# A change to a kernel

A Trainium2 kernel in raw Bass. Each change is traced through the code before it is run; then its result is given, and at the end why.

## The inputs

From the reference program:

~~~python
kernel_name = 'mk_macaron_d2_jaxref_r8_4740b2'
~~~

The reference program's inputs, by name, type and shape:

~~~text
L0_attn_x: float32 [1, 2048, 128]
L0_attn_time_decay: float32 [1, 1, 128]
L0_attn_time_first: float32 [1, 1, 128]
L0_attn_time_mix_k: float32 [1, 1, 128]
L0_attn_time_mix_v: float32 [1, 1, 128]
L0_attn_time_mix_r: float32 [1, 1, 128]
L0_attn_Wk: float32 [128, 128]
L0_attn_Wv: float32 [128, 128]
L0_attn_Wr: float32 [128, 128]
L0_attn_Wo: float32 [128, 128]
L0_ffn_router_w: float32 [128, 8]
L0_ffn_router_b: float32 [8]
L0_ffn_w1: float32 [8, 128, 512]
L0_ffn_b1: float32 [8, 512]
L0_ffn_w2: float32 [8, 512, 128]
L0_ffn_b2: float32 [8, 128]
L1_attn_gamma: float32 [128]
L1_attn_w_qkv: float32 [128, 3072]
L1_attn_w_out: float32 [1024, 128]
L1_ffn_w_gate: int32 [384, 128]
L1_ffn_w_up: int32 [384, 128]
L1_ffn_w_down: int32 [128, 384]
~~~

## The kernel

This version passes the check below. Parts that the changes do not touch are left out, as marked.

~~~python
import concourse.bass as bass
from concourse import mybir
from concourse.alu_op_type import AluOpType as ALU
from contextlib import ExitStack
fp32 = mybir.dt.float32
fp32r = mybir.dt.float32r
int32 = mybir.dt.int32
ACT = mybir.ActivationFunctionType
AX = mybir.AxisListType
ds = bass.ds
C = 128
T = 2048
CH = 512
NC = T // CH
NT = T // 128
TPC = CH // 128
# ... lines 17 to 19 left out
HEADS, DH = 16, 64
# ... lines 21 to 27 left out
SCORE_SCALE = DH ** -0.5
NO_STATE = -1e38
EXCLUDE = -3.0e38
# ... lines 31 to 43 stand in the diff
COPY_GROUP = 2
ACC = GROUPS // 2
# ... lines 46 to 62 stand in the diff
NORMS = ((0, 0), (0, 1), (0, 2), (1, 0), (0, 3), (1, 1), (2, 0), (1, 2), (2, 1), (1, 3), (2, 2), (2, 3))
ROUTE_AT = (-18, 0, 22, 60, 98, 136, 174, 193)
# ... lines 65 to 76 left out
def macaron_kernel(nc, a, out, g_scratch, l_scratch, r_scratch):
    ctx = ExitStack()
    with ctx:
        def sb(name, shape, dt=fp32, where=ctx):
            return where.enter_context(nc.sbuf_tensor(name, shape, dt))
        def sem(name):
            return ctx.enter_context(nc.semaphore(name))
# ... lines 84 to 87 left out
        ident = sb("ident", [128, 128])
# ... lines 89 to 137 left out
        two = ExitStack()
# ... lines 139 to 141 left out
        qb = [sb(f"qb{i}", [DH + 1, T], fp32r, two) for i in range(2)]
# ... lines 143 to 150 left out
        wv_raw = sb("wv_raw", [C, 2 * DH], where=two)
        wv_hl = sb("wv_hl", [C, 2, 2 * DH], fp32r, two)
        v_raw = sb("v_raw", [128, NT, 2 * DH], where=two)
# ... lines 154 to 160 stand in the diff
        l_col = sb("l_col", [128, 2, TPC], where=two)
        qk_low2 = sb("qk_low2", [C, CH], where=two)
        r_col = sb("r_col", [128, 2, TPC], where=two)
# ... lines 164 to 167 left out
        o_raw = xn[:, 0:2 * CH].rearrange("p (a n) -> p a n", a=2)
        r_bc = xn[:, 2 * CH:3 * CH]
# ... lines 170 to 177 left out
        ps = ctx.enter_context(nc.psum_tensor("ps", [128, 8, CH], fp32))
# ... lines 179 to 187 left out
        x_ready = sem("x_ready")
# ... lines 189 to 208 left out
        wv_loaded, wo_loaded = sem("wv_loaded"), sem("wo_loaded")
        qkw_hi, qkw_lo, vw_hi, vw_lo = sem("qkw_hi"), sem("qkw_lo"), sem("vw_hi"), sem("vw_lo")
        v_ps, v_out, v_hi, v_lo = sem("v_ps"), sem("v_out"), sem("v_hi"), sem("v_lo")
# ... lines 212 to 215 left out
        m_ready, mt_ps, mt_done, m_loaded = sem("m_ready"), sem("mt_ps"), sem("mt_done"), sem("m_loaded")
        st_ps, raw_done, ph_done, pl_done, pv_done = (
            sem("st_ps"), sem("raw_done"), sem("ph_done"), sem("pl_done"), sem("pv_done"))
        s_ps, s_max = sem("s_ps"), sem("s_max")
        half_sum, all_sum, l_ps, l_done, o_done = (
            sem("half_sum"), sem("all_sum"), sem("l_ps"), sem("l_done"), sem("o_done"))
# ... lines 222 to 228 stand in the diff
            return ds(c * CH, CH)
        def sums_bank(c):
            return 6 + c % 2
        def spare_bank(c):
            return 6 + (c + 1) % 2
        def chunk_of(head, c):
            return NC * head + c
        def before(head, c, by):
            c -= by
            while c < 0:
                head, c = head - 1, c + NC
            return head, c
        def exists(head):
            return not isinstance(head, int) or head >= 0
        def wait_hi_moved(eng, head, par, n):
            eng.wait_ge(hi_moved[par], 16 * MOVES_HI * (2 * (head - (2 if par == 0 else par)) + n + 1))
        def wait_lo_moved(eng, head, par, n):
            eng.wait_ge(lo_moved[par][n % 2], 16 * MOVES_LO * (head - (2 if par == 0 else par) + n // 2 + 1))
        def wait_first_moved(eng, n):
            eng.wait_ge(first_moved[n], 16 * 4)
        def slots(g):
# ... lines 250 to 279 stand in the diff
            elif k == 2:
# ... lines 281 to 288 stand in the diff
            return sum((k == 1) == rwkv for k, _ in NORMS[:i])
        CONST = 3 + E + 2
        L1_CONST = 5
        @block.sync
        def _(sp):
            def load_x(c):
                sp.dma_start(x[:, chunk(c)], a["xT"][:, chunk(c)]).then_inc(x_loaded[c], 16)
# ... lines 296 to 327 left out
            for j in range(2 * NC):
                sp.wait_ge(gt_done, j + 1)
                rows = g_scratch[j // NC, :, chunk(j % NC)]
                sp.dma_start(rows, g_t[:, :]).then_inc(g_stored, 16)
                sp.wait_ge(g_stored, 16 * (j + 1))
                for e in range(E):
                    if j > 0:
                        sp.wait_ge(y_gate, E * (j - 1) + e + 1)
                    sp.dma_start(g_bc[:, e, :], g_scratch[j // NC, e:e + 1, chunk(j % NC)].to_broadcast([128, CH])).then_inc(g_loaded[e], 16)
            sp.wait_ge(y_add, 2 * E * NC)
            sp.dma_start(wgu_i, a["w_gate_upT"]).then_inc(l1_loaded, 16)
# ... lines 339 to 346 stand in the diff
            def load_sums(head, c):
                sp.wait_ge(l_stored, 16 * (chunk_of(head, c) + 1))
                sp.dma_start(l_col[:, c % 2, :], l_scratch[ds(head, 1), chunk(c)].rearrange("a (p t) -> (a p) t", p=128)).then_inc(l_loaded, 16)
            def store_inverse(head, c):
                sp.wait_ge(r_ready, chunk_of(head, c) + 1)
                sp.dma_start(r_scratch[ds(head, 1), chunk(c)].rearrange("a (p t) -> (a p) t", p=128), r_col[:, c % 2, :]).then_inc(r_stored, 16)
            def load_inverse(head, c):
                sp.wait_ge(r_stored, 16 * (chunk_of(head, c) + 1))
                sp.dma_start(r_bc, r_scratch[ds(head, 1), chunk(c)].to_broadcast([128, CH])).then_inc(r_loaded, 16)
            def move_high(head, par, n, hi):
                sp.wait_ge(hi_done, chunk_of(head, n) + 1)
                cols = chunk(n)
# ... lines 359 to 361 left out
            def move_low(head, par, n, lo):
                sp.wait_ge(lo_done, chunk_of(head, n) + 1)
                cols = chunk(n)
# ... lines 365 to 372 left out
            def load_o(head, par):
                for rows in (slice(0, DH), slice(DH, 128)):
                    sp.dma_start(w_o[par][rows, :], a["w_out"][ds(head * DH, DH), :]).then_inc(wo_loaded, 16)
            def window(pair, par, project, late_project, qk_after, v_after):
                head = 2 * pair + par
                last = isinstance(head, int) and head == HEADS - 1
                for c in range(NC):
                    scaled, summed = before(head, c, 2), before(head, c, 1)
# ... lines 381 to 394 stand in the diff
                            load_qk(head + 3)
# ... lines 396 to 398 left out
                        if not (isinstance(head, int) and head == 0):
                            sp.wait_ge(out_ps, NC * head)
                        load_o(head + 1, 1 - par)
# ... lines 402 to 412 stand in the diff
            load_qk(0)
# ... lines 414 to 417 left out
            for n in range(NC):
                cols = chunk(n)
# ... lines 420 to 424 left out
                sp.dma_start(ka[0][0:DH, cols].bitcast(fp32), lo[DH:128, :]).then_inc(first_moved[n], 16)
            for n in range(NC):
                cols = chunk(n)
                hi, lo = low_half[:, cols], high_half[:, cols]
                for dst, src in ((kb[0][0:DH, cols], hi[DH:128, :]), (qb[0][0:DH, cols], lo[0:DH, :])):
                    sp.dma_start(dst.bitcast(fp32), src).then_inc(rest_moved, 16)
# ... lines 431 to 441 stand in the diff
                window(pair, 0, True, True, True, False)
                window(pair, 1, True, True, True, True)
            window(PAIRS - 2, 0, True, True, True, False)
# ... lines 445 to 452 stand in the diff
        def _(pool):
            nc.gpsimd.memset(ident[:, :], 0.0).then_inc(const_step, 1)
# ... lines 455 to 475 left out
            def low_x(t):
                for j, base in enumerate(ROUTE_AT):
                    if t - base == R_LOW:
                        cols = chunk(j % NC)
# ... lines 480 to 482 left out
            def add_expert(n):
                cols = chunk(n // E % NC)
# ... lines 485 to 526 left out
            def quant_ffn(k):
                for c in range(NC):
                    at = k * NC + c
                    for ht in range(HT1):
                        pool.wait_ge(f_hi, at * HT1 + ht + 1)
                        pool.wait_ge(f_down, PRIME + at)
                        nc.gpsimd.tensor_tensor(f_l[:, ht, :], f_hid[:, ht, :], f_h[:, ht, :].bitcast(fp32),
                                                ALU.subtract).then_inc(f_lo, 1)
# ... lines 535 to 553 left out
            def scale(head, c):
                k = chunk_of(head, c)
                pool.wait_ge(r_loaded, 16 * (k + 1))
                pool.wait_ge(o_done, k + 1)
                nc.gpsimd.tensor_tensor(o_raw[:, c % 2, :], o_raw[:, c % 2, :], r_bc, ALU.mult).then_inc(o_scaled, 1)
            def window(pair, par, project):
                head = 2 * pair + par
                last = isinstance(head, int) and head == HEADS - 1
                for c in range(NC):
                    for g in range(GROUPS):
# ... lines 564 to 570 stand in the diff
                        if (c, g) == (1, 1) and project:
# ... lines 572 to 574 left out
            def attention():
# ... lines 576 to 581 left out
                for pair in range(1, PAIRS - 1):
                    window(pair, 0, True)
# ... lines 584 to 589 stand in the diff
        @block.tensor
        def _(pe):
            mm = nc.tensor.matmul
# ... lines 593 to 676 left out
            def first_product(t):
# ... lines 678 to 687 left out
                cols = slice(ht * 128, ht * 128 + 128)
# ... lines 689 to 700 left out
            def mixtures():
                pe.wait_ge(const_ready, CONST)
                pe.wait_ge(b1_loaded, 16)
                mm(ps[0:UNITS, 5, 0:128], b1[:, :], ident[:, :], start=True, stop=True).then_inc(b1_ps, 1)
                for t in range(-HEAD_START, TICKS + TAIL):
                    if 0 <= t < TICKS:
                        first_product(t)
                    if 0 <= t - LAG < TICKS:
# ... lines 709 to 715 stand in the diff
                        pe.wait_ge(f_prod, PRIME + max((k * NC + c - 1) * HT1 + ht + 1, 0))
                        for g in range(2):
                            w = wgu[:, g, ht * 128:ht * 128 + 128]
                            mm(ps[:, 2 * ht + g, :], w, x_h[:, chunk(c)], start=True, stop=False)
# ... lines 720 to 726 stand in the diff
                        last = mm(ps[:, 6 + c % 2, :], wd[:, ht, :], f_l[:, ht, :], start=False, stop=(ht == HT1 - 1))
                    last.then_inc(f_down, 1)
                pe.wait_ge(dequantised, 2)
                gate_and_up(0)
                for c in range(1, NC):
                    gate_and_up(c)
                    down(c - 1)
                down(NC - 1)
# ... lines 735 to 746 left out
            def score_pair(head, par, q, first_bank=4):
                it, half = PAIR_AT[q]
                if q == PAIR_AT.index((0, half)) and head == 0:
                    for n in (2 * half, 2 * half + 1):
                        wait_first_moved(pe, n)
                elif q == PAIR_AT.index((0, half)):
# ... lines 753 to 773 stand in the diff
                for j in range(2):
# ... lines 775 to 779 left out
            def values(head, par, c, g):
# ... lines 781 to 785 left out
                bank = sums_bank(c)
# ... lines 787 to 794 left out
            def column_sums(head, c, bank):
                pe.wait_ge(all_sum, PIECES * (chunk_of(head, c) + 1))
                mm(ps[0:1, bank, :], inv_c[:, 0:1], l_sum[:, :], start=True, stop=True).then_inc(l_ps, 1)
            def project_out(head, par, c, bank):
                k = chunk_of(head, c)
                if c == 0:
                    pe.wait_ge(wo_loaded, 32 * (head + 1))
                pe.wait_ge(o_scaled, k + 1)
                mm(ps[:, bank, :], w_o[par][:, :], o_raw[:, c % 2, :], start=True, stop=True).then_inc(out_ps, 1)
# ... lines 804 to 810 stand in the diff
                    pe.wait_ge(out_add, k - 1)
                elif kind == "v":
                    pe.wait_ge(v_out, V_STEPS * (pair + 1) + n + 1)
                elif kind == "qk":
                    pe.wait_ge(hi_done, NC * (head + 2) + n + 1)
                    pe.wait_ge(lo_done, NC * (head + 2) + n + 1)
# ... lines 817 to 834 stand in the diff
                            if late_project:
# ... lines 836 to 850 stand in the diff
                        project_qk(1 - par, NC - 1, spare)
                    spare = spare_bank(c)
                    for i, (at, kind, n) in enumerate(plan):
                        if at != g:
                            continue
                        if i == 0:
                            if exists(before(head, c, 1)[0]):
                                pe.wait_ge(o_done, chunk_of(head, c))
                        else:
# ... lines 860 to 866 stand in the diff
                            project_out(scaled[0], par if c >= 2 else 1 - par, scaled[1], spare)
                        elif kind == "v":
                            if n == 0:
                                pe.wait_ge(vw_lo, pair + 2)
                            project_v(n, spare)
                        elif kind == "qk":
# ... lines 873 to 901 stand in the diff
            def attention():
                pe.wait_ge(xl_done, NC * 4)
                pe.wait_ge(l1_const, L1_CONST)
# ... lines 905 to 912 stand in the diff
                            pe.wait_ge(qkw_lo, 2)
# ... lines 914 to 916 left out
                    elif NC < q <= 2 * NC:
                        b = q - NC - 1
                        if b == 0:
                            pe.wait_ge(vw_lo, 1)
# ... lines 921 to 934 stand in the diff
                    window(pair, 0, True, True, True)
                    window(pair, 1, True, True, True)
                window(PAIRS - 1, 0, True, False, True)
# ... lines 938 to 952 stand in the diff
            def layer_norm(k):
                for c in range(NC):
                    act.wait_ge(ln_cen, NC * k + c + 1)
                    af(late_sqr[:, chunk(c)], late_cen[:, chunk(c)], ACT.Square).then_inc(ln_sq, 1)
                for c in range(NC):
                    act.wait_ge(ln_var, NC * k + c + 1)
                    af(ln_s[:, TPC * c:TPC * c + TPC], ps[:, 4 + c, 0:TPC], ACT.Sqrt, bias=eps[:, 0:1]).then_inc(ln_std, 1)
# ... lines 960 to 1035 left out
            def quant_ffn(k):
                high_parts(2 * k + 2)
                for c in range(NC):
                    at = k * NC + c
                    for ht in range(HT1):
                        act.wait_ge(f_ps, at * HT1 + ht + 1)
                        af(f_sig[:, ht, :], ps[:, 2 * ht, :], ACT.Sigmoid, scale=QUANT_SCALE).then_inc(f_sigmoid, 1)
                    for ht in range(HT1):
                        act.wait_ge(f_prod, PRIME + at * HT1 + ht + 1)
                        act.wait_ge(f_down, PRIME + at)
                        af(f_h[:, ht, :], f_hid[:, ht, :], ACT.Copy).then_inc(f_hi, 1)
# ... lines 1047 to 1061 left out
            def copy_v(pair, b, bank):
# ... lines 1063 to 1065 left out
                af(v_raw[:, TPC * b:TPC * b + TPC, :].rearrange("p t d -> p (t d)"), ps[:, bank, :], ACT.Copy).then_inc(v_out, 1)
            def high_v(pair, head, par):
                act.wait_ge(v_out, V_STEPS * (pair + 1))
                if par == 1 or not (isinstance(head, int) and head == 0):
                    act.wait_ge(pv_done, GROUPS * NC * (head - 1))
                af(v_hl[:, par, :, 0:DH], v_raw[:, :, par * DH:par * DH + DH], ACT.Copy).then_inc(v_hi, 1)
            def turn_maxima(head, part, bank):
# ... lines 1073 to 1080 stand in the diff
                if not (isinstance(k, int) and k == 0):
                    act.wait_ge(l_stored, 16 * k)
                af(l_row[:, :], ps[0:1, bank, :], ACT.Copy).then_inc(l_done, 1)
# ... lines 1084 to 1092 stand in the diff
                n = GROUPS * chunk_of(head, c) + g
                earlier = exists(before(head, c, 1)[0])
                act.wait_ge(st_ps, n + 1)
                if earlier:
                    act.wait_ge(half_sum if g < GROUPS // 2 else all_sum, PIECES * chunk_of(head, c))
                    act.wait_ge(pl_done, n - 7)
                s_t = ps[:, 2 * (g % 2):2 * (g % 2) + 2, :]
                af(slots(g), s_t, ACT.Exp).then_inc(raw_done, 1)
                if earlier or g >= 4:
                    act.wait_ge(pv_done, n - 3)
                af(p_h[:, g % 4, :, :], s_t, ACT.Exp).then_inc(ph_done, 1)
# ... lines 1104 to 1110 stand in the diff
                    if g == COPY_GROUP and exists(summed[0]):
                        copy_out(*summed)
                    if c == 0 and g == LATE_QK and late_project:
                        high_qk(head + 1, 1 - par, NC - 1, spare_bank(NC - 1), qk_hi, True)
                    for at, kind, n in plan:
# ... lines 1116 to 1130 stand in the diff
                main_chunk(pair, par, 0, has_next, project, late_project)
                if project:
# ... lines 1133 to 1137 left out
            def attention():
# ... lines 1139 to 1142 left out
                for head in range(2):
                    for n in range(NC):
                        high_qk(head, head, n, n, low_half[:, chunk(NC * head + n)], False)
# ... lines 1146 to 1152 stand in the diff
                wait_hi_moved(act, 1, 1, NC - 1)
                for n in (NC - 2, NC - 1):
# ... lines 1155 to 1171 left out
        def _(dve):
            tt = nc.vector.tensor_tensor
            stt = nc.vector.scalar_tensor_tensor
# ... lines 1175 to 1190 left out
            def layer_norm(k):
# ... lines 1192 to 1195 left out
                for c in range(NC + 1):
                    if c < NC:
                        tiles = slice(TPC * c, TPC * c + TPC)
# ... lines 1199 to 1345 left out
            def quant_ffn(k):
                low_parts(2 * k + 2)
                def add_down(c):
                    dve.wait_ge(f_down, PRIME + k * NC + c + 1)
                    stt(x[:, chunk(c)], ps[:, 6 + c % 2, :], 0.5 * QUANT_SCALE, x[:, chunk(c)],
                        ALU.mult, ALU.add).then_inc(x_ready, 1)
                for c in range(NC):
                    for ht in range(HT1):
                        n = (k * NC + c) * HT1 + ht
                        dve.wait_ge(f_sigmoid, n + 1)
                        stt(f_sig[:, ht, :], ps[:, 2 * ht, :], QUANT_SCALE, f_sig[:, ht, :], ALU.mult, ALU.mult).then_inc(f_silu, 1)
                        dve.wait_ge(f_silu, n + 1)
                        if n >= HT1:
                            dve.wait_ge(f_lo, n + 1 - HT1)
                        stt(f_hid[:, ht, :], ps[:, 2 * ht + 1, :], QUANT_SCALE, f_sig[:, ht, :], ALU.mult, ALU.mult).then_inc(f_prod, 1)
                    if c > 0:
                        add_down(c - 1)
                add_down(NC - 1)
# ... lines 1364 to 1372 left out
            def first_half_sum(head, c, i):
                k = chunk_of(head, c)
                cols = slice(i * PIECE, i * PIECE + PIECE)
# ... lines 1376 to 1379 left out
                nc.vector.tensor_reduce(p_raw[:, ACC, cols, 0], p_raw[:, 0:ACC, cols, :].rearrange("p g n b -> p n g b"),
                                        AX.XY, ALU.add).then_inc(half_sum, 1)
            def whole_sum(head, c, i):
                k = chunk_of(head, c)
                cols = slice(i * PIECE, i * PIECE + PIECE)
# ... lines 1385 to 1393 stand in the diff
            def maximum(head, q, first_bank=4):
                it, half = PAIR_AT[q]
                dve.wait_ge(s_ps, MAXIMA * head + q + 1)
# ... lines 1397 to 1403 stand in the diff
                k = chunk_of(head, c)
                dve.wait_ge(l_loaded, 16 * (k + 1))
                if not (isinstance(k, int) and k == 0):
                    dve.wait_ge(o_scaled, k)
                nc.vector.reciprocal(r_col[:, c % 2, :], l_col[:, c % 2, :]).then_inc(r_ready, 1)
# ... lines 1409 to 1435 stand in the diff
                    elif exists(summed[0]):
                        whole_sum(*summed, g)
                    if c == 0 and g in LATE_LOW and late_project:
                        low_qk(head + 1, 1 - par, LATE_LOW[g], spare_bank(NC - 1), qk_hi, qk_low[LATE_LOW[g] % 2], True)
                    if (c, g) in LOW_QK and project:
# ... lines 1441 to 1469 stand in the diff
                    main_chunk(pair, par, c, has_next, project, late_project)
            def attention():
# ... lines 1472 to 1483 stand in the diff
                    window(pair, 0, True, True, True)
# ... lines 1485 to 1496 stand in the diff
            nc.vector.tensor_copy(wgu[:, :, :], wgu_i).then_inc(dequantised, 1)
# ... lines 1498 to 1504 left out
def kernel(**inputs):
# ... lines 1506 to 1533 left out
    g_scratch = nc.dram_tensor("g_scratch", (2, E, T), fp32, kind="Internal").ap()
# ... lines 1535 to 1539 left out
~~~

## The check

Each version is built for the chip and then run in the instruction-level simulator with its race detector on. The run must end, and the outputs must be finite and agree with the reference within bounds. A version can fail by a data race, a semaphore race, a deadlock, NaN or inf, wrong values, a read of memory that it has not written, or a refusal by the build. The simulator fills memory that was never written with NaN and refuses most reads of bytes that still belong to an earlier tile. The race detector takes semaphore waits and drains, with what follows from them, as order. Queue order serves between TensorE's matmuls and transposes, except in the row-tile case below; on another engine it does not order a compute instruction's write after an earlier compute instruction's read, whatever the distance. It also counts as data races, when nothing orders them, two engines on one PSUM bank and 32-partition quadrant, reads included; two matmuls from different row tiles of one tiling mode into one bank and quadrant; and two Pool instructions in which different Q7 cores both read or both write the same 16 partitions, the cores being counted from each operand's start partition. A wait on an engine's compute instruction covers its earlier compute instructions. Most reads of SBUF or PSUM bytes last written under another tensor's name are refused, padding included.

## Change 1, to the kernel above

~~~diff
--- before.py
+++ after.py
@@ -31,13 +31,14 @@
 LAG = 4
 PV_LAG = 3
 PRIME = 1
-PAIRS_OF_MAXIMA = ((0, 1, 1, 1, 1, 1, 1, 2), (1,) * 8, (1,) * 8, (1,) * 8)
+REST_OF_MAXIMA = ((1,) * 8, (1, 1, 0, 0, 0, 0, 0, 0), (0,) * 8, (0,) * 8)
+NEXT_MAXIMA = ((0,) * 8, (0, 0, 1, 1, 1, 1, 1, 1), (1,) * 8, (1, 1, 1, 0, 1, 1, 1, 2))
+AHEAD = sum(map(sum, NEXT_MAXIMA))
 PAIR_AT = ([(it, 0) for it in range(8)] + [(it, 1) for it in range(8)]
            + [(it, half) for it in range(8, NT) for half in range(2)])
 MAXIMA = 2 * NT
-OPENING_MAXIMA = ((3, 3, 3, 3, 3, 3, 2, 0), (1, 1, 2, 1, 1, 2, 1, 2), (1, 1, 2, 1, 1, 2, 1, 2), (1, 1, 2, 1, 1, 2, 1, 1))
-OPENING_END, OPENING_TURN_END, OPENING_TURN = 6, (2, 1), (4, "turn", 0)
-FIRST_MAXIMA = 8 + TPC
+PART = NT // 2
+FIRST_MAXIMA = 2 * PART
 V_STEPS = NT // TPC
 V_SPLIT = ((0, 3), (1, 0))
 SCALE_GROUP = 3
@@ -46,17 +47,18 @@
 PIECES = 4
 PIECE = CH // PIECES
 MOVES_HI, MOVES_LO = 4, 2
-SPARE = (((4, "turn", 1), (5, "sums", 0), (7, "out", 0)),
-         ((3, "v", 0), (4, "sums", 0), (5, "turn", 0), (6, "v", 1), (7, "out", 0)),
+SPARE = (((5, "sums", 0), (7, "out", 0)),
+         ((3, "v", 0), (4, "sums", 0), (5, "turn", 1), (6, "v", 1), (7, "out", 0)),
          ((3, "v", 2), (5, "sums", 0), (6, "v", 3), (7, "out", 0)),
          ((3, "qk", 0), (4, "sums", 0), (5, "qk", 1), (6, "out", 0), (7, "qk", 2)))
 LOW_QK = {(3, 4): 0, (3, 6): 1}
 LATE_LOW = {0: 2, 2: 3}
 LATE_QK = 1
 LAST_ADD = 7
-TURN_END = 5
-END_SUMS, END_INVERT, END_SCALE, END_OUT = 4, 5, 6, 7
-END_TURN, END_LATE_OUT, END_LATE_ADD = 3, 5, 6
+REST_END, NEXT_END, NEXT_TURN = (1, 2), (3, 2), (3, 3)
+TURN_BANK, OPENING_TURN = 4, 18
+TURN_AT = AHEAD - sum(NEXT_MAXIMA[NEXT_TURN[0]][NEXT_TURN[1]:])
+LATE_OUT, END_SUMS, END_OUT = 6, 4, 5
 TICKS = 2 * NC * UNITS
 TAIL = LAG + 6
 HEAD_START = 18
@@ -154,7 +156,7 @@
         w_o = [sb(f"w_o{i}", [128, C], where=two) for i in range(2)]
         m_part = sb("m_part", [128, NT, 2], where=two)
         m_col = [sb(f"m_col{i}", [128, NT], where=two) for i in range(2)]
-        m_t = sb("m_t", [NT - TPC, 128], fp32r, two)
+        m_t = sb("m_t", [PART, 128], fp32r, two)
         qk_hi = sb("qk_hi", [C, CH], where=two)[:, :]
         l_sum = sb("l_sum", [128, CH], where=two)
         l_row = sb("l_row", [1, CH], where=two)
@@ -222,7 +224,7 @@
         l_stored, l_loaded = sem("l_stored"), sem("l_loaded")
         r_ready, r_stored, r_loaded, o_scaled = sem("r_ready"), sem("r_stored"), sem("r_loaded"), sem("o_scaled")
         out_ps, out_add = sem("out_ps"), sem("out_add")
-        end_l, end_r, end_o, end_ps = sem("end_l"), sem("end_r"), sem("end_o"), sem("end_ps")
+        end_l, end_r, end_o = sem("end_l"), sem("end_r"), sem("end_o")
         stored = sem("stored")
         block = ctx.enter_context(nc.Block())
         def chunk(c):
@@ -250,30 +252,23 @@
             return p_raw[:, g if g < ACC else g + 1, :, :].rearrange("p n b -> p b n")
         def spare_plan(head, c, par, project, has_next):
             plan = []
-            opening = isinstance(head, int) and head == 0
-            if opening and c == 0:
-                return [(7, "turn", 1)]
-            for at, kind, n in SPARE[c] + ((OPENING_TURN,) if opening and c == 2 else ()):
+            for at, kind, n in SPARE[c]:
                 if kind == "v" and not (project and par == 0):
                     continue
                 if kind == "qk" and not project:
-                    continue
-                if kind == "turn" and n == 0 and not has_next:
-                    continue
-                if kind == "turn" and opening and c != 2:
                     continue
                 if kind == "sums" and not exists(before(head, c, 1)[0]):
                     continue
                 if kind == "out" and not exists(before(head, c, 2)[0]):
                     continue
                 plan.append((at, kind, n))
-            return sorted(plan)
-        def maxima_plan(head, c):
-            if isinstance(head, int) and head == 0:
-                if c == 0:
-                    return 0, OPENING_MAXIMA[0], FIRST_MAXIMA
-                return 1, OPENING_MAXIMA[c], sum(map(sum, OPENING_MAXIMA[1:c]))
-            return head + 1, PAIRS_OF_MAXIMA[c], sum(map(sum, PAIRS_OF_MAXIMA[:c]))
+            return plan
+        def maxima_plan(head, c, g, has_next):
+            rest = sum(map(sum, REST_OF_MAXIMA[:c])) + sum(REST_OF_MAXIMA[c][:g])
+            ahead = sum(map(sum, NEXT_MAXIMA[:c])) + sum(NEXT_MAXIMA[c][:g])
+            if REST_OF_MAXIMA[c][g] > 0:
+                return [(head, AHEAD + rest + i) for i in range(REST_OF_MAXIMA[c][g])]
+            return [(head + 1, ahead + i) for i in range(NEXT_MAXIMA[c][g])] if has_next else []
         def wait_x(eng, k, c):
             if k == 0:
                 eng.wait_ge(x_loaded[c], 16)
@@ -281,8 +276,10 @@
                 eng.wait_ge(rwkv_added, c + 1)
             elif k == 1 or k == 3:
                 eng.wait_ge(y_add, E * ((k // 2) * NC + c + 1))
+            elif k == 5:
+                eng.wait_ge(out_add, NC * (HEADS - 1) + c + 1)
             else:
-                eng.wait_ge(x_ready, PRIME + NC * (k - 4) + c + 1)
+                eng.wait_ge(x_ready, PRIME + c + 1)
         def norm_index(k, c):
             return NORMS.index((k, c))
         def earlier_norms(i, rwkv):
@@ -339,8 +336,8 @@
             sp.dma_start(wd_i, a["w_downT"]).then_inc(l1_loaded, 16)
             def maxima_row(head, par, part):
                 sp.wait_ge(mt_done, 2 * head + part + 1)
-                cols = slice(0, CH) if part == 0 else slice(CH, T)
-                sp.dma_start(qb[par][DH:DH + 1, cols].bitcast(fp32), m_t[0:TPC if part == 0 else NT - TPC, :].bitcast(fp32)).then_inc(m_loaded, 16)
+                cols = ds(part * PART * 128, PART * 128)
+                sp.dma_start(qb[par][DH:DH + 1, cols].bitcast(fp32), m_t[:, :].bitcast(fp32)).then_inc(m_loaded, 16)
             def store_sums(head, c):
                 sp.wait_ge(l_done, chunk_of(head, c) + 1)
                 sp.dma_start(l_scratch[ds(head, 1), chunk(c)], l_row[:, :]).then_inc(l_stored, 16)
@@ -381,14 +378,12 @@
                     if c == 0 and late_project:
                         move_high(head + 1, 1 - par, 2, qk_hi)
                         move_low(head + 1, 1 - par, 2, qk_low[0])
-                    if exists(scaled[0]) and not (last and c > 0):
+                    if exists(scaled[0]):
                         store_inverse(*scaled)
                         load_inverse(*scaled)
                     if c == 0 and late_project:
                         move_high(head + 1, 1 - par, 3, qk_hi)
                         move_low(head + 1, 1 - par, 3, qk_low[1])
-                    if c == 0:
-                        maxima_row(head, par, 1)
                     if c == 2 and not last:
                         if qk_after:
                             sp.wait_ge(qkw_lo, head + 3)
@@ -402,11 +397,13 @@
                     if c == NC - 1 and project:
                         move_high(head + 2, par, 0, qk_hi)
                         move_low(head + 2, par, 0, qk_low[0])
-                    if exists(summed[0]) and not last:
+                    if c == NC - 1 and not last:
+                        maxima_row(head + 1, 1 - par, 0)
+                    if exists(summed[0]):
                         store_sums(*summed)
                         load_sums(*summed)
-                    if c == (2 if isinstance(head, int) and head == 0 else 1) and not last:
-                        maxima_row(head + 1, 1 - par, 0)
+                    if c == 1:
+                        maxima_row(head, par, 1)
                     if c == NC - 1 and project:
                         move_high(head + 2, par, 1, qk_hi)
                         move_low(head + 2, par, 1, qk_low[1])
@@ -431,11 +428,11 @@
             for n in range(NC):
                 move_high(1, 1, n, low_half[:, chunk(NC + n)])
                 move_low(1, 1, n, high_half[:, chunk(NC + n)])
+            maxima_row(0, 0, 0)
             sp.wait_ge(qkw_lo, 2)
             load_qk(2)
             sp.wait_ge(vw_lo, 1)
             load_v(1)
-            maxima_row(0, 0, 0)
             window(0, 0, True, False, True, False)
             window(0, 1, True, True, True, True)
             for pair in range(1, PAIRS - 2):
@@ -445,8 +442,10 @@
             window(PAIRS - 2, 1, True, True, False, False)
             window(PAIRS - 1, 0, False, True, False, False)
             window(PAIRS - 1, 1, False, False, False, False)
+            store_inverse(HEADS - 1, NC - 2)
+            load_inverse(HEADS - 1, NC - 2)
             for c in range(NC):
-                sp.wait_ge(x_ready, PRIME + NC * 2 + c + 1)
+                sp.wait_ge(x_ready, PRIME + NC + c + 1)
                 sp.dma_start(out[:, chunk(c)], x[:, chunk(c)]).then_inc(stored, 16)
             sp.wait_ge(stored, 16 * NC)
         @block.gpsimd
@@ -564,7 +563,7 @@
                         low_part(head, c, g)
                         if g == SCALE_GROUP:
                             scaled = before(head, c, 2)
-                            if exists(scaled[0]) and not (last and c > 0):
+                            if exists(scaled[0]):
                                 scale(*scaled)
                         if (c, g) == V_SPLIT[par] and (par == 0 or project):
                             low_v(head + 1, 1 - par)
@@ -584,6 +583,7 @@
                     window(pair, 1, True)
                 window(PAIRS - 1, 0, False)
                 window(PAIRS - 1, 1, False)
+                scale(HEADS - 1, NC - 2)
             quant_ffn(0)
             attention()
             quant_ffn(1)
@@ -709,7 +709,7 @@
                         second_product(t - LAG)
                     route(t)
                     rwkv(t)
-            def quant_ffn(k, before):
+            def quant_ffn(k):
                 def gate_and_up(c):
                     pe.wait_ge(xl_done, NC * (2 * k + 2) + c + 1)
                     for ht in range(HT1):
@@ -720,7 +720,7 @@
                             last = mm(ps[:, 2 * ht + g, :], w, x_l[:, chunk(c)], start=False, stop=True)
                         last.then_inc(f_ps, 1)
                 def down(c):
-                    pe.wait_ge(x_ready, PRIME + NC * (before - 3) + max(c - 1, 0))
+                    pe.wait_ge(x_ready, PRIME + NC * k + max(c - 1, 0))
                     for ht in range(HT1):
                         pe.wait_ge(f_lo, (k * NC + c) * HT1 + ht + 1)
                         mm(ps[:, 6 + c % 2, :], wd[:, ht, :], f_h[:, ht, :], start=(ht == 0), stop=False)
@@ -753,21 +753,21 @@
                     wait_hi_moved(pe, head, par, 2 * half + 1)
                     for n in (2 * half, 2 * half + 1):
                         wait_lo_moved(pe, head, par, n)
-                free = q if head > 0 or q >= FIRST_MAXIMA else max(q - 1, 0)
+                free = q if head > 0 or q >= AHEAD else max(q - 1, 0)
                 pe.wait_ge(s_max, PRIME + MAXIMA * head + free)
                 for b in range(2):
                     last = mm(ps[:, first_bank + b, :], qa[par][:, it * 128:it * 128 + 128], ka[par][:, chunk(2 * half + b)],
                               start=True, stop=True)
                 last.then_inc(s_ps, 1)
             def turn_maxima(head, par, part, bank):
-                tiles = slice(0, TPC) if part == 0 else slice(TPC, NT)
+                tiles = ds(part * PART, PART)
                 pe.wait_ge(m_ready, 2 * head + part + 1)
-                mm(ps[0:tiles.stop - tiles.start, bank, 0:128], m_col[par][:, tiles], ident[:, :],
+                mm(ps[0:PART, bank, 0:128], m_col[par][:, tiles], ident[:, :],
                    start=True, stop=True).then_inc(mt_ps, 1)
             def scores_t(head, par, c, g):
                 n = GROUPS * chunk_of(head, c) + g
-                if g == 0 and c < 2:
-                    pe.wait_ge(m_loaded, 16 * (2 * head + c + 1))
+                if g == 0 and c % 2 == 0:
+                    pe.wait_ge(m_loaded, 16 * (2 * head + c // 2 + 1))
                 if not (isinstance(n, int) and n < 2):
                     pe.wait_ge(raw_done, n - 1)
                     pe.wait_ge(ph_done, n - 1)
@@ -804,7 +804,7 @@
             def evicted(head, pair, c, kind, n):
                 k = chunk_of(head, c)
                 if kind == "turn":
-                    pe.wait_ge(mt_done, 2 * (head + 1 - n) + n + 1)
+                    pe.wait_ge(mt_done, 2 * head + 2)
                 elif kind == "sums":
                     pe.wait_ge(l_done, k)
                 elif kind == "out":
@@ -817,18 +817,18 @@
             def main_chunk(pair, par, c, has_next, project, late_project):
                 head = 2 * pair + par
                 last = isinstance(head, int) and head == HEADS - 1
-                plan = [] if last else spare_plan(head, c, par, project, has_next)
-                of, counts, start = maxima_plan(head, c)
-                pairs = iter(range(start, MAXIMA))
+                plan = spare_plan(head, c, par, project, has_next)
                 for g in range(GROUPS):
                     scores_t(head, par, c, g)
-                    maxima = counts[g] if has_next else 0
-                    if maxima > 0:
-                        score_pair(of, of % 2, next(pairs))
+                    pairs = maxima_plan(head, c, g, has_next)
+                    if (c, g) == (NEXT_TURN[0], NEXT_TURN[1] + 1) and has_next:
+                        pe.wait_ge(mt_done, 2 * head + 3)
+                    for of, q in pairs[:1]:
+                        score_pair(of, of % 2, q)
                     if g == PV_LAG:
                         if c > 0:
                             then = (head, pair, c - 1)
-                            previous = [] if last else spare_plan(head, c - 1, par, project, has_next)
+                            previous = spare_plan(head, c - 1, par, project, has_next)
                         else:
                             then = (head - 1, pair + par - 1, NC - 1)
                             previous = spare_plan(head - 1, NC - 1, 1 - par, late_project, True) if exists(head - 1) else []
@@ -836,15 +836,16 @@
                                 previous.append((0, "qk", 3))
                         for _, kind, n in previous[-1:]:
                             evicted(*then, kind, n)
-                        if last and c > 0:
-                            pe.wait_ge(x_ready, PRIME + NC + c - 1) if c > 1 else pe.wait_ge(out_add, NC * (HEADS - 1))
                     if g >= PV_LAG:
                         values(head, par, c, g - PV_LAG)
                     elif exists(before(head, c, 1)[0]):
                         earlier = before(head, c, 1)
                         values(earlier[0], par if c > 0 else 1 - par, earlier[1], GROUPS - PV_LAG + g)
-                    for _ in range(1, maxima):
-                        score_pair(of, of % 2, next(pairs))
+                    for of, q in pairs[1:]:
+                        score_pair(of, of % 2, q)
+                    if (c, g) == NEXT_TURN and has_next:
+                        pe.wait_ge(s_max, PRIME + MAXIMA * (head + 1) + TURN_AT)
+                        turn_maxima(head + 1, 1 - par, 0, TURN_BANK)
                     if c == 0 and g == LATE_QK and late_project:
                         spare = spare_bank(NC - 1)
                         evicted(head - 1, pair + par - 1, NC - 1, "qk", 2)
@@ -860,7 +861,7 @@
                             evicted(head, pair, c, plan[i - 1][1], plan[i - 1][2])
                         scaled, summed = before(head, c, 2), before(head, c, 1)
                         if kind == "turn":
-                            turn_maxima(head + 1 - n, par if n == 1 else 1 - par, n, spare)
+                            turn_maxima(head, par, 1, spare)
                         elif kind == "sums":
                             column_sums(*summed, spare)
                         elif kind == "out":
@@ -873,29 +874,12 @@
                             if n == 0:
                                 pe.wait_ge(qkw_lo, head + 3)
                             project_qk(par, n, spare)
-                    if last:
-                        if (c, g) == (0, END_TURN):
-                            pe.wait_ge(o_done, chunk_of(head, c))
-                            turn_maxima(head, par, 1, spare)
-                        if (c, g) == (0, END_LATE_OUT):
-                            project_out(HEADS - 2, 0, 2, 4)
-                        if g == END_SUMS:
-                            if c == 0:
-                                pe.wait_ge(mt_done, 2 * HEADS)
-                            else:
-                                pe.wait_ge(o_done, chunk_of(head, c))
-                            end_sums(*before(head, c, 1), spare)
-                        if g == END_OUT:
-                            pe.wait_ge(end_r, c + 1)
-                            end_out(c, spare)
             def end_sums(head, c, bank):
                 pe.wait_ge(all_sum, PIECES * (chunk_of(head, c) + 1))
                 mm(ps[:, bank, :], inv_c[:, :], l_sum[:, :], start=True, stop=True).then_inc(end_l, 1)
-            def end_out(i, bank):
-                pe.wait_ge(end_o, i + 1)
-                if i == 1:
-                    pe.wait_ge(wo_loaded, 32 * HEADS)
-                mm(ps[:, bank, :], w_o[0 if i == 0 else 1][:, :], o_raw[:, (i + 1) % 2, :], start=True, stop=True).then_inc(end_ps, 1)
+            def end_out(bank):
+                pe.wait_ge(end_o, 1)
+                mm(ps[:, bank, :], w_o[(HEADS - 1) % 2][:, :], o_raw[:, (NC - 1) % 2, :], start=True, stop=True).then_inc(out_ps, 1)
             def window(pair, par, has_next, project, late_project):
                 for c in range(NC):
                     main_chunk(pair, par, c, has_next, project, late_project)
@@ -905,8 +889,11 @@
                 pe.wait_ge(qkw_lo, 1)
                 for n in range(NC):
                     project_qk(0, n, n)
-                for q in range(FIRST_MAXIMA):
+                for q in range(AHEAD):
                     score_pair(0, 0, q, 4 + 2 * (q % 2))
+                    if q == OPENING_TURN:
+                        pe.wait_ge(v_out, V_STEPS)
+                        turn_maxima(0, 0, 0, 0)
                     if 1 <= q <= NC:
                         n = q - 1
                         if n == 0:
@@ -921,14 +908,9 @@
                         pe.wait_ge(lo_done, NC + b + 1)
                         pe.wait_ge(hi_done, NC + b + 1)
                         project_v(b, b)
-                pe.wait_ge(s_max, PRIME + FIRST_MAXIMA)
-                turn_maxima(0, 0, 0, 6)
                 pe.wait_ge(mt_done, 1)
-                pe.wait_ge(v_out, V_STEPS)
+                pe.wait_ge(s_max, PRIME + AHEAD)
                 pe.wait_ge(rest_moved, 16 * 2 * NC)
-                wait_hi_moved(pe, 1, 1, NC - 1)
-                for n in (NC - 2, NC - 1):
-                    wait_lo_moved(pe, 1, 1, n)
                 window(0, 0, True, True, False)
                 window(0, 1, True, True, True)
                 for pair in range(1, PAIRS - 1):
@@ -938,15 +920,17 @@
                 window(PAIRS - 1, 1, False, False, False)
                 for g in range(GROUPS - PV_LAG, GROUPS):
                     values(HEADS - 1, 1, NC - 1, g)
-                end_sums(HEADS - 1, NC - 1, 4)
-                end_out(NC, 5)
+                end_sums(HEADS - 1, NC - 1, END_SUMS)
+                pe.wait_ge(out_add, NC * HEADS - 2)
+                project_out(HEADS - 1, 1, NC - 2, LATE_OUT)
+                end_out(END_OUT)
             mixtures()
             layer_norm(3)
-            quant_ffn(0, 3)
+            quant_ffn(0)
             layer_norm(4)
             attention()
             layer_norm(5)
-            quant_ffn(1, 5)
+            quant_ffn(1)
         @block.scalar
         def _(act):
             af = nc.scalar.activation
@@ -1073,8 +1057,7 @@
                 act.wait_ge(mt_ps, 2 * head + part + 1)
                 if not (isinstance(head, int) and head == 0 and part == 0):
                     act.wait_ge(m_loaded, 16 * (2 * head + part))
-                rows = slice(0, TPC if part == 0 else NT - TPC)
-                af(m_t[rows, :], ps[rows, bank, 0:128], ACT.Copy).then_inc(mt_done, 1)
+                af(m_t[:, :], ps[0:PART, bank, 0:128], ACT.Copy).then_inc(mt_done, 1)
             def row_sums(head, c, bank):
                 k = chunk_of(head, c)
                 act.wait_ge(l_ps, k + 1)
@@ -1084,9 +1067,7 @@
             def copy_out(head, c):
                 k = chunk_of(head, c)
                 act.wait_ge(pv_done, GROUPS * (k + 1))
-                if isinstance(head, int) and head == HEADS - 1 and c > 0:
-                    act.wait_ge(end_ps, c)
-                elif not (isinstance(k, int) and k < 2):
+                if k >= 2:
                     act.wait_ge(out_ps, k - 1)
                 af(o_raw[:, c % 2, :], ps[:, sums_bank(c), :], ACT.Copy).then_inc(o_done, 1)
             def exponentials(head, c, g):
@@ -1104,7 +1085,7 @@
             def main_chunk(pair, par, c, has_next, project, late_project):
                 head = 2 * pair + par
                 last = isinstance(head, int) and head == HEADS - 1
-                plan = [] if last else spare_plan(head, c, par, project, has_next)
+                plan = spare_plan(head, c, par, project, has_next)
                 summed = before(head, c, 1)
                 for g in range(GROUPS):
                     exponentials(head, c, g)
@@ -1116,15 +1097,15 @@
                         if at != g:
                             continue
                         if kind == "turn":
-                            turn_maxima(head + 1 - n, n, spare_bank(c))
+                            turn_maxima(head, 1, spare_bank(c))
                         elif kind == "sums":
                             row_sums(*summed, spare_bank(c))
                         elif kind == "v":
                             copy_v(pair + 1, n, spare_bank(c))
                         elif kind == "qk":
                             high_qk(head + 2, par, n, spare_bank(c), qk_hi, True)
-                    if last and (c, g) == (0, END_TURN):
-                        turn_maxima(head, 1, spare_bank(c))
+                    if (c, g) == NEXT_TURN and has_next:
+                        turn_maxima(head + 1, 0, TURN_BANK)
                     if (c, g) == V_SPLIT[par] and (par == 0 or project):
                         high_v(pair + par, head + 1, 1 - par)
             def window(pair, par, has_next, project, late_project):
@@ -1146,7 +1127,7 @@
                 for b in range(V_STEPS):
                     copy_v(0, b, b)
                 high_v(0, 0, 0)
-                turn_maxima(0, 0, 6)
+                turn_maxima(0, 0, 0)
                 for n in range(NC):
                     wait_first_moved(act, n)
                 act.wait_ge(rest_moved, 16 * 2 * NC)
@@ -1385,9 +1366,7 @@
                 if i == 0:
                     dve.wait_ge(raw_done, GROUPS * (k + 1))
                     dve.wait_ge(half_sum, PIECES * (k + 1))
-                    if isinstance(head, int) and head == HEADS - 1:
-                        dve.wait_ge(end_l, c + 1)
-                    elif not (isinstance(k, int) and k == 0):
+                    if k > 0:
                         dve.wait_ge(l_ps, k)
                 nc.vector.tensor_reduce(l_sum[:, cols], p_raw[:, ACC:GROUPS + 1, cols, :].rearrange("p g n b -> p n g b"),
                                         AX.XY, ALU.add).then_inc(all_sum, 1)
@@ -1397,7 +1376,7 @@
                 nc.vector.tensor_reduce(m_part[:, it, half:half + 1], ps[:, first_bank:first_bank + 2, :].rearrange("p b n -> p (b n)"),
                                         AX.X, ALU.max).then_inc(s_max, 1)
             def maxima_end(head, par, part):
-                tiles = slice(0, TPC) if part == 0 else slice(TPC, NT)
+                tiles = ds(part * PART, PART)
                 dve.wait_ge(s_max, PRIME + MAXIMA * head + (FIRST_MAXIMA if part == 0 else MAXIMA))
                 nc.vector.tensor_reduce(m_col[par][:, tiles], m_part[:, tiles, :], AX.X, ALU.max, negate=True).then_inc(m_ready, 1)
             def invert(head, c):
@@ -1409,27 +1388,18 @@
             def add_out(head, c, bank):
                 dve.wait_ge(out_ps, chunk_of(head, c) + 1)
                 stt(x[:, chunk(c)], ps[:, bank, :], 1.0 / C, x[:, chunk(c)], ALU.mult, ALU.add).then_inc(out_add, 1)
-            def end_invert(i, bank):
-                dve.wait_ge(end_l, i + 1)
-                if i == 0:
-                    dve.wait_ge(o_scaled, NC * (HEADS - 1) - 1)
-                nc.vector.reciprocal(r_bc, ps[:, bank, :]).then_inc(end_r, 1)
-            def end_scale(i):
-                dve.wait_ge(end_r, i + 1)
-                dve.wait_ge(o_done, NC * (HEADS - 1) + i)
-                at = o_raw[:, (i + 1) % 2, :]
-                tt(at, at, r_bc, ALU.mult).then_inc(end_o, 1)
-            def end_add(i, bank):
-                dve.wait_ge(end_ps, i + 1)
-                c = (i - 1) % NC
-                stt(x[:, chunk(c)], ps[:, bank, :], 1.0 / C, x[:, chunk(c)], ALU.mult, ALU.add).then_inc(out_add if i == 0 else x_ready, 1)
+            def end_invert(bank):
+                dve.wait_ge(end_l, 1)
+                nc.vector.reciprocal(qk_hi, ps[:, bank, :]).then_inc(end_r, 1)
+            def end_scale():
+                dve.wait_ge(end_r, 1)
+                dve.wait_ge(o_done, NC * HEADS)
+                at = o_raw[:, (NC - 1) % 2, :]
+                tt(at, at, qk_hi, ALU.mult).then_inc(end_o, 1)
             def main_chunk(pair, par, c, has_next, project, late_project):
                 head = 2 * pair + par
                 last = isinstance(head, int) and head == HEADS - 1
                 summed = before(head, c, 1)
-                of, counts, start = maxima_plan(head, c)
-                pairs = iter(range(start, MAXIMA))
-                opening = isinstance(head, int) and head == 0
                 for g in range(GROUPS):
                     if g >= GROUPS // 2:
                         first_half_sum(head, c, g - GROUPS // 2)
@@ -1441,29 +1411,18 @@
                         low_qk(head + 2, par, LOW_QK[c, g], spare_bank(c), qk_hi, qk_low[LOW_QK[c, g] % 2], True)
                     if g == 0:
                         scaled, added = before(head, c, 2), before(head, c, 3)
-                        if c > 0 and exists(added[0]) and not last:
+                        if c > 0 and exists(added[0]):
                             add_out(*added, spare_bank(c - 1))
-                        if last and c > 0:
-                            end_add(c - 1, spare_bank(c - 1))
-                        if exists(scaled[0]) and not (last and c > 0):
+                        if exists(scaled[0]):
                             invert(*scaled)
-                        if c == 0 and not (isinstance(head, int) and head == 0):
-                            maxima_end(head, par, 1)
-                    if (c, g) == (OPENING_TURN_END if opening else (1, TURN_END)) and has_next:
+                    if (c, g) == REST_END:
+                        maxima_end(head, par, 1)
+                    if (c, g) == NEXT_END and has_next:
                         maxima_end(head + 1, 1 - par, 0)
-                    if (c, g) == (NC - 1, LAST_ADD) and not last:
+                    if (c, g) == (NC - 1, LAST_ADD):
                         add_out(head, c - 2, spare_bank(c))
-                    if last:
-                        if (c, g) == (0, END_LATE_ADD):
-                            add_out(HEADS - 2, 2, 4)
-                        if g == END_INVERT:
-                            end_invert(c, spare_bank(c))
-                        if g == END_SCALE:
-                            end_scale(c)
-                    for _ in range(counts[g] if has_next else 0):
-                        maximum(of, next(pairs))
-                    if opening and (c, g) == (0, OPENING_END):
-                        maxima_end(0, 0, 1)
+                    for of, q in maxima_plan(head, c, g, has_next):
+                        maximum(of, q)
             def window(pair, par, has_next, project, late_project):
                 main_chunk(pair, par, 0, has_next, project, late_project)
                 for c in range(1, NC):
@@ -1472,12 +1431,13 @@
                 low_parts(3)
                 for n in range(NC):
                     low_qk(0, 0, n, n, low_half[:, chunk(n)], high_half[:, chunk(n)], False)
-                for q in range(FIRST_MAXIMA):
+                for q in range(AHEAD):
                     maximum(0, q, 4 + 2 * (q % 2))
+                    if q == FIRST_MAXIMA - 1:
+                        maxima_end(0, 0, 0)
                     if 1 <= q <= NC:
                         n = q - 1
                         low_qk(1, 1, n, n, low_half[:, chunk(NC + n)], high_half[:, chunk(NC + n)], False)
-                maxima_end(0, 0, 0)
                 window(0, 0, True, True, False)
                 window(0, 1, True, True, True)
                 for pair in range(1, PAIRS - 1):
@@ -1485,12 +1445,13 @@
                     window(pair, 1, True, True, True)
                 window(PAIRS - 1, 0, True, False, True)
                 window(PAIRS - 1, 1, False, False, False)
+                invert(HEADS - 1, NC - 2)
                 for i in range(PIECES):
                     whole_sum(HEADS - 1, NC - 1, i)
-                end_add(NC - 1, spare_bank(NC - 1))
-                end_invert(NC, 4)
-                end_scale(NC)
-                end_add(NC, 5)
+                end_invert(END_SUMS)
+                end_scale()
+                add_out(HEADS - 1, NC - 2, LATE_OUT)
+                add_out(HEADS - 1, NC - 1, END_OUT)
             mixtures()
             layer_norm(3)
             dve.wait_ge(l1_loaded, 16 * 3)
~~~

### Trace

1. Hunks in order.
 - Constants: `REST_OF_MAXIMA`, `NEXT_MAXIMA`, `AHEAD`, `PART`, `FIRST_MAXIMA`, `SPARE`, `NEXT_TURN`, `TURN_AT` and the end constants.
 - `m_t`: 12 rows become `[PART, 128]`. `end_ps` is dropped.
 - `spare_plan` and `maxima_plan`: the last head gets an ordinary plan, and maxima split between head and head+1.
 - `wait_x`: norm 5 waits on `out_add`; `x_ready` is renumbered.
 - SP: `maxima_row` in halves of 1024 columns, moved to c==3 (next head, part 0) and c==1 (own part 1); a tail inverse.
 - Pool: the last head is scaled normally, with one tail `scale`.
 - PE: split maxima, part 0 turned in bank 4, a new opening and tail, removed move waits.
 - ACT: `turn_maxima`, `copy_out`.
 - DVE: `maxima_end` places, regular adds and inverts, a new tail using `qk_hi`.

2. Counts. `NEXT_MAXIMA` sums 0+6+8+8, so `AHEAD` = 22. `REST_OF_MAXIMA` sums 8+2 = 10, and 32 = `MAXIMA`. `FIRST_MAXIMA` = 16, and the first 16 entries of `PAIR_AT` are tiles 0..7 in both halves, which is part 0. Before (3,2) the next head has 6+8+1+1 = 16 maxima, so `NEXT_END` waits for values already issued on DVE. `TURN_AT` = 22-(0+1+1+1+2) = 17, exactly those through (3,2). `REST_END` at (1,2) follows 22+8+2 = 32. A group has REST or NEXT, never both, and q runs 22..31 of head, then 0..21 of head+1, so `s_ps` and `s_max` stay monotone.

3. Bank 4 for the turn. Can PE overwrite scores that DVE still reads? `pe.wait_ge(s_max, ... + TURN_AT)` covers all 17 maxima read from banks 4 and 5. NEXT_MAXIMA[3][3] is 0, so (3,3) scores nothing. At (3,4), `pe.wait_ge(mt_done, 2 * head + 3)` precedes `score_pair`, so ACT has finished reading bank 4. At ACT's (3,3) the plan's `high_qk` precedes the turn; PE issues the turn first and `project_qk` after it, without waiting on `mt_done` between. There is no cycle.

4. Rows of maxima. `m_ready` and `mt_done` count (0,0), (0,1), (1,0), (1,1): DVE gives opening, (1,2), (3,2), and ACT gives opening, (1,5), (3,3). ACT waits `m_loaded` at 16*(2*head+part) before rewriting `m_t`; for head+1 part 0 that is 16*(2*head+2), the row SP moves at c==1. PE's c=0 wait is 2*head+1 and its c=2 wait 2*head+2, matching columns 0..1023 and 1024..2047. The DMA is 8x128 = 1024 elements into 1024 columns. SP at c==1 needs ACT's (1,5), which needs DVE's (1,2) and `m_loaded` of part 0; none waits on PE's (2,0). At c==3 SP first needs `lo_done` of (3,4), which comes after PE's (3,3) and ACT's `high_qk` there, then waits `mt_done`, which ACT's turn raises next; the next head's (0,0) can proceed. No deadlock.

5. WAR on `m_part` and `m_col`. DVE's queue does not order a write after a read. At (1,2) `maxima_end` reads tiles 8..15 while `maximum(head + 1, 0)` writes tile 0: disjoint. Tile 8 is rewritten at q=16, whose `s_ps` follows a PE wait on a later `s_max`; that covers the read. At (3,2) part 0 is read and q=16 writes tile 8: disjoint again. `m_col[par]` is rewritten two heads after PE read it, and `s_ps` waits lie between.

6. Opening. Banks alternate 4/5 and 6/7, and `free` = q-1 for q<22 means q=2 waits for q=0's read. From q=22 `free` = q. DVE mirrors the banks. At q=18 PE waits `v_out` at `V_STEPS`, so bank 0 has been copied; q=5..8 did those projections. `m_ready` 1 comes after q=15 on DVE. PE then waits `mt_done` 1 before `scores_t` takes banks 0..3, and `s_max` 22 before banks 6 and 7 serve sums.

7. Does removing PE's full `hi_moved` wait leave `score_pair(1, 1, 0)` meeting a partial count? Its n=1 threshold is 16*4*2 = 128, and SP issues head 1's four sets without a shared buffer to hold them apart. The Trainium skill warns that several DMAs in flight may mix on one semaphore. However ACT still executes `wait_hi_moved(act, 1, 1, NC - 1)` and the lo loop over `(NC - 2, NC - 1)` before its window. PE at head 0's (0,2) waits `raw_done`, which an `exponentials` after those waits increments. `score_pair(1, 1, 0)` comes at (1,2), so all 16 moves are already ordered before it. Closed. For later heads `qk_hi` is shared, and each late set is requested after the earlier one.

8. SP's `maxima_row(0, 0, 0)` now precedes `load_qk(2)` and `load_v(1)`. The opening turn needs `qkw_lo` 2 and `vw_lo` 1, not 3 or 2. The weight-splitting lines are left out; the printed requests wait `qkw_lo` 2 and `vw_lo` 1 first, and PE asks for 3 only in the window. No printed line closes a cycle.

9. REST scores read `qa[par]` and `ka[par]` during c=0 and (1,0..1). Head+2's moves into them wait `hi_done` of a projection PE issues at (3,3), later than those reads. Closed.

10. Last head. Its plan is sums and out in every chunk, plus the turn in c=1. `out` at c=2 handles (15,0), at c=3 (15,1); DVE adds them at (3,0) and (3,7), giving `out_add` 61 and 62. PE's value wait before c=3 is `out_add` 61 for bank 7, which fits. `copy_out` of k=63 waits `out_ps` 62, (15,1)'s output, the prior user of `o_raw` slot 1.

11. Tail. DVE `invert(15,2)` needs `l_loaded` 63*16 (SP at c==3) and `o_scaled` 62 (Pool at c=3). SP then stores and loads the inverse, and Pool scales to 63. Meanwhile DVE's `whole_sum` needs `l_ps` 63, supplied by sums at (3,4). PE's `end_sums` uses bank 4, whose maxima DVE finished in c=1; `all_sum` covers that. PE then needs `out_add` 62 and `o_scaled` 63, writes bank 6, and after `end_o` writes bank 5. DVE's `end_scale` waits `o_done` 64 and needs neither of PE's later outputs. ACT's tail `copy_out` is in left-out lines unaltered by the diff; the removed `end_scale` needed the same 64. No cycle.

12. Who owns `qk_hi` at the end? Last written by ACT under that name, last moved for head 15. `wait_hi_moved` and `wait_lo_moved` on PE precede head 15's scores, whose `s_ps` DVE awaited, so DMA and DVE reads are ordered before `nc.vector.reciprocal(qk_hi, ...)`. The operand is 128x512 fp32, with one PSUM input; `end_r` orders the next read. `end_scale` writes slot 1 while Pool holds slot 0.

13. Next norm. `out_add` 60+c+1 matches chunk c, and `x_ready` becomes PRIME+1..4 for FFN 0 and PRIME+5..8 for FFN 1, as `wait_x`, `down` and the store use. One change remains: bank 6's last read now follows `end_scale`, so PE may enter `layer_norm(5)` first. PE's norm lines are left out. The printed ACT line reads variances in banks 4+c, made after `ln_cen`, which DVE issues after its adds. If chunk 2's mean used bank 6, `out_add` 63 would order it. An early mean in bank 6 would already conflict in norm 4, where `down(2)` can still be unread there after PRIME+1. Nothing printed shows a conflict.

14. Weighing. No certain fault was met. The riskiest new access is part 0's turn in bank 4, between score pairs, closed by the `TURN_AT` wait on one side and `pe.wait_ge(mt_done, 2 * head + 3)` on the other; second is head 1's first maxima, closed through ACT's waits. What remains is in the unprinted norm and weight-splitting lines. The forecast is a pass.

Verdict before the run: it passes the check (chance of passing: 85 in 100).

### Result

The version passed the check. It also gave the right result on a Trainium2 chip.

## Why change 1 passed

A near version failed with a data race:

~~~text
PsumBankConflict: PSUM bank conflict (core 0): PE WRITE(ps) and the earlier DVE READ(ps) both use PSUM bank 4, partitions 0-31, and nothing orders them: the earlier instruction is DVE instruction #769 and engine PE is only synchronized with DVE instructions through #768.
Prior Instruction I-22825 : DVE TensorReduce wait:S[s_ps]>=49 out=[dt.float32@m_part_set+16:[[32, 128], [1, 1]]] in=[dt.float32@ps_set+2048:[[4096, 128], [1, 1024]]] op=AluOpType.max axis=AxisListType.X  update:S[s_max]++1
[cut]
~~~

From that version to this one:

~~~diff
--- before.py
+++ after.py
@@ -58,4 +58,5 @@
 REST_END, NEXT_END, NEXT_TURN = (1, 2), (3, 2), (3, 3)
 TURN_BANK, OPENING_TURN = 4, 18
+TURN_AT = AHEAD - sum(NEXT_MAXIMA[NEXT_TURN[0]][NEXT_TURN[1]:])
 LATE_OUT, END_SUMS, END_OUT = 6, 4, 5
 TICKS = 2 * NC * UNITS
@@ -844,4 +845,5 @@
                         score_pair(of, of % 2, q)
                     if (c, g) == NEXT_TURN and has_next:
+                        pe.wait_ge(s_max, PRIME + MAXIMA * (head + 1) + TURN_AT)
                         turn_maxima(head + 1, 1 - par, 0, TURN_BANK)
                     if c == 0 and g == LATE_QK and late_project:
~~~

The riskiest place is the part-0 turn of the next head at (3,3). It writes bank 4, the bank that score pairs fill and DVE's `maximum` reads.

`turn_maxima` waits `m_ready`, raised by `maxima_end` at (3,2), which stands before that group's `maximum` in DVE's code. So `m_ready` covers q=0..15 only. The last pair, q=16, was scored by PE with `s_max` at 16 past the head's base, which again covers q=0..15.

The near version lacked the extra wait. Its message names a DVE read waiting `S[s_ps]>=49` = 32*1+16+1, which is head 1, q=16, of banks 4 and 5. PE was ordered only through #768, likely that `maxima_end`. The PE write to bank 4, partitions 0-31, is likely the turn, which has `PART` = 8 rows; the message does not name its instruction.

Here `pe.wait_ge(s_max, PRIME + MAXIMA * (head + 1) + TURN_AT)`, with `TURN_AT` = 22-5 = 17, covers q=16. After the turn, `pe.wait_ge(mt_done, 2 * head + 3)` at (3,4) holds the next score until ACT has read the bank.

The rule, in the check's text and the Trainium skill's PSUM page, is that two engines may not use one bank and 32-partition quadrant unordered, reads included. This version passed on the chip; no chip run of the near one is shown.

The trace in hindsight. The forecast was right. Step 3, with `TURN_AT` = 17 from step 2, decided it, and step 14 ranked that access first. It did not say that `m_ready` stops at q=15, which is what makes the wait necessary; the near message shows it.

Step 7's "all 16 moves" counts the high moves only: `MOVES_HI, MOVES_LO = 4, 2` over four sets gives 16 high and 8 low moves, 24 in all. Its ordering through ACT's waits stands.

Steps 8, 11 and 13 rest partly on left-out lines: the weight splitting, ACT's tail `copy_out`, and PE's norms. Step 13's remark on norm 4 is a guess. The pass settles these doubts for the check; the chip gave right values in its run.

To carry over. When a change puts another use into a PSUM bank that two engines already share, count which reads each existing wait covers: a semaphore raised before the last read of that bank in the reader's code leaves that read unordered.
